# A change to a kernel

A Trainium2 kernel in raw Bass. Each change is traced through the code before it is run; then its result is given, and at the end why.

## The inputs

From the reference program:

~~~python
kernel_name = 'mk_vit_tower_postln_d1_tok_img1024_r4_1daa1b'
~~~

The reference program's inputs, by name, type and shape:

~~~text
x: float32 [32, 256, 64, 2]
L0_tok_log_dt: float32 [256]
L0_tok_inv_A_real: float32 [256, 64]
L0_tok_A_imag: float32 [256, 64]
L0_tok_B_ri: float32 [256, 64, 2]
L0_attn_time_decay: float32 [256]
L0_attn_time_first: float32 [256]
L0_attn_W_tm: float32 [256, 768]
L0_attn_g1: float32 [256]
L0_attn_b1: float32 [256]
L0_attn_tmk: float32 [1, 1, 256]
L0_attn_tmv: float32 [1, 1, 256]
L0_attn_tmr: float32 [1, 1, 256]
L0_attn_W_cm: float32 [256, 1024]
L0_attn_W_cp: float32 [1024, 256]
L0_attn_g2: float32 [256]
L0_attn_b2: float32 [256]
L0_attn_cmk: float32 [1, 1, 256]
L0_attn_cmr: float32 [1, 1, 256]
L0_ffn_w1_w: float32 [1024, 256]
L0_ffn_w1_s: float32 [1024]
L0_ffn_w2_w: float32 [1024, 256]
L0_ffn_w2_s: float32 [1024]
L0_ffn_h1_w: float32 [1024, 1024]
L0_ffn_h1_s: float32 [1024]
L0_ffn_h2_w: float32 [1024, 1024]
L0_ffn_h2_s: float32 [1024]
L0_ffn_w3_w: float32 [256, 1024]
L0_ffn_w3_s: float32 [256]
~~~

## The kernel

This version passes the check below. Parts that the changes do not touch are left out, as marked.

~~~python
from contextlib import ExitStack
import concourse.bass as bass
from concourse import mybir
F32 = mybir.dt.float32
I32 = mybir.dt.int32
F32R = mybir.dt.float32r
ALU = mybir.AluOpType
ACT = mybir.ActivationFunctionType
P = 128
NB = 32
T = 256
C = 256
NS = 64
F = 1024
NT = 8
# ... lines 16 to 18 left out
FT = F // P
LN = CT * NB
# ... lines 21 to 23 left out
QG = 32
HX = QC * 2 * 16
R16 = 16
# ... lines 27 to 29 left out
SIGMOID, LN_EXP, GELU, SILU = 2, 6, 10, 18
SPLIT = 12
PIECE = 1024
NPIECE = 22
RING = 4
# ... lines 35 to 37 left out
for _name, _n in (("w", CT), ("u", CT), ("tmk", CT), ("tmv", CT), ("tmr", CT), ("g1", CT), ("b1", CT),
                  ("g2", CT), ("b2", CT), ("cmk", CT), ("cmr", CT), ("s1", FT), ("s2", FT), ("sh1", FT),
                  ("sh2", FT), ("s3", CT)):
    COLS[_name] = (sum(n for _, n in COLS.values()), _n)
NCOL = sum(n for _, n in COLS.values())
class Line:
    def __init__(self, sem, steps):
        self.sem, self.steps, self.at = sem, steps, 0
    def step(self, name):
        assert self.steps[self.at] == name, (self.steps[self.at], name)
        self.at = (self.at + 1) % len(self.steps)
        return self.sem, 1
    def value(self, name, n):
        return len(self.steps) * n + self.steps.index(name) + 1
def after(eng, line, name, n):
    if not (isinstance(n, int) and n < 0):
        eng.wait_ge(line.sem, line.value(name, n))
def build(nc, c_in, log_dt, a_re, a_im, b_ri, par, w_tm, w_cs, w1, w2, h1, h2, w3, out, tpq, wlo):
    ctx = ExitStack()
    with ctx:
        def sb(name, shape, dt=F32, stack=ctx):
            return stack.enter_context(nc.sbuf_tensor(name, shape, dt))
        def sem(name):
            return ctx.enter_context(nc.semaphore(name))
# ... lines 62 to 64 left out
        W_h1 = sb("W_h1", [P, FT, F], F32R)
        W_h2 = sb("W_h2", [P, FT, F], F32R)
        W_3 = sb("W_3", [P, FT, C], F32R)
# ... lines 68 to 77 left out
        pq = sb("pq", [P, 2, QC, 2, R16])
        cbt = sb("cbt", [P, 2, QC, 2, NB])
        bd = sb("bd", [P, QC, 2, 2 * NB])
        Vr = sb("Vr", [P, QC, C])
        Vi = sb("Vi", [P, QC, C])
        Vt = sb("Vt", [P, 2, C])
# ... lines 84 to 89 stand in the diff
        xpc = sb("xpc", [P, CT, TOK])
        kk = sb("kk", [P, 2, 2, TOK])
        hres = sb("hres", [P, 2, CT, TOK])
        hx = sb("hx", [P, 2, CT, TOK], F32R)
        ha = sb("ha", [P, 3, 2, TOK], F32R)
# ... lines 95 to 98 left out
        flag = sb("flag", [P, NPIECE + 2])
        flag_i = sb("flag_i", [P, 1], I32)
        lo_w = sb("lo_w", [P, C], F32R)
        staging = ExitStack()
        st = sb("st", [P, RING, PIECE], stack=staging)
        staging.close()
        hb = sb("hb", [P, 2, FT, TOK], F32R)
        setup = ExitStack()
        EX = sb("EX", [P, 2, QP], stack=setup)
        EN = sb("EN", [P, 2, QP], stack=setup)
        EQ = sb("EQ", [P, 2, QP], stack=setup)
        EI = sb("EI", [P, 2, QP], I32, stack=setup)
# ... lines 111 to 117 stand in the diff
        rw = sb("rw", [P, LN, W9])
        mw = sb("mw", [P, LN, W9])
        sw = sb("sw", [P, LN, W9])
        aw = sb("aw", [P, LN, W9])
        e1 = sb("e1", [P, 2, LN, W9])
        e2 = sb("e2", [P, 2, LN, W9])
        t3 = sb("t3", [P, LN, W9])
        bank = [ctx.enter_context(nc.psum_tensor(f"bank{i}", [P, 512], F32)) for i in range(8)]
        S_ST, S_CP, S_A, S_G = 4, 5, 6, 7
# ... lines 127 to 133 left out
        def cur(w):
            return w[..., 1:W9]
        def prv(w):
            return w[..., 0:NT]
        def half(w, h):
            return w[:, h * NB:(h + 1) * NB, :]
# ... lines 140 to 145 left out
        def grid(v):
            return v.rearrange("p q (a b) -> p q a b", b=R16)
        def power(q0, ri, s, n=2):
            v = pq[:, ri, q0:q0 + n, s]
            return (v.unsqueeze(3) if s else v.unsqueeze(2)).broadcast_to([P, n, R16, R16])
# ... lines 151 to 157 left out
        lnA = t3[:].rearrange("p l t -> p (l t)")
        hs1, rs1 = lnA[:, 0:TOK], lnA[:, TOK:2 * TOK]
        sq1 = e2[:, 1].rearrange("p l t -> p (l t)")[:, 0:CT * TOK].rearrange("p (c n) -> p c n", c=CT)
# ... lines 161 to 168 left out
        ld_p = [sem(f"ld_p{i}") for i in range(RING)]
        put_l = [sem(f"put_l{i}") for i in range(RING)]
        w_hi = sem("w_hi")
        w_lo = sem("w_lo")
        w_nz = sem("w_nz")
        fl_sum = sem("fl_sum")
# ... lines 175 to 181 stand in the diff
        su_act = sem("su_act")
# ... lines 183 to 195 stand in the diff
        b_act = Line(sem("b_act"), ["sq", "kp0", "kp1", "rp0", "rp1", "lnv", "rstd", "rr", "sq3", "lnv3", "rstd3"])
        b_vec = Line(sem("b_vec"), ["xc", "nt", "nv", "ny", "xn", "xg0", "xg1", "r0", "r1"]
                     + [s for i in range(4) for s in (f"k{2*i}", f"k{2*i+1}", f"q{i}")]
                     + ["rv", "x2", "xc3", "nt3", "nv3", "ny3", "h", "hi", "lo"])
        c_pool = Line(sem("c_pool"), [f"l{u}" for u in range(24)])
        c_pe = Line(sem("c_pe"), ["w0", "w1"] + [s for m in range(2, 8) for s in (f"w{m}", f"k{m-2}")] + ["k6", "k7"]
                    + ["h20", "h21", "h22", "y0", "y1", "y2", "h23"] + [f"y{m}" for m in range(3, 8)])
        c_act = Line(sem("c_act"), [f"s{m}" for m in range(8)] + [f"g1{m}" for m in range(8)]
                     + [f"g2{m}" for m in range(8)])
        c_vec = Line(sem("c_vec"), [s for m in range(8) for s in (f"g{m}", f"i{m}")] + [f"i{u}" for u in range(8, 24)]
                     + ["y0", "y1"])
        d_pool = Line(sem("d_pool"), ["sum", "sum_sq"])
        d_pe = Line(sem("d_pe"), ["mean", "var"])
        d_act = Line(sem("d_act"), ["sq", "lnv", "rstd"])
        d_vec = Line(sem("d_vec"), ["xc", "nt", "nv", "ny", "o"])
# ... lines 211 to 219 left out
        def has(stage, n):
            lag = "ABCD".index(stage)
            return not isinstance(n, int) or 0 <= n - lag < CH
        def more(n):
            return not isinstance(n, int) or n + 1 < CH
        def chunk(dram, n):
            return dram[bass.ds(n, 1)].rearrange("o p x -> (o p) x")
        pieces = []
        for j, (w, W) in enumerate(((w1, W_1), (w2, W_2))):
            for c in range(CT):
                pieces.append((w[:, c], W[:, c],
                               wlo[c:LO_H1:2, :, j * P:(j + 1) * P].rearrange("m p x -> p m x"), P))
        for c in range(FT):
            pieces.append((h1[:, c], W_h1[:, c],
                           wlo[LO_H1 + 4 * c:LO_H1 + 4 * c + 4].rearrange("m p x -> p m x"), C))
        for c in range(FT):
            pieces.append((h2[:, c], W_h2[:, c], wlo[LO_H2 + c:LO_W3:FT].rearrange("m p x -> p m x"), C))
        for j in range(2):
            s = slice(4 * j, 4 * j + 4)
# ... lines 239 to 244 stand in the diff
            if step[0] == "k":
                return [LO_H1 + 4 * int(step[1]) + i for i in range(4)]
            if step[0] == "h":
                return [LO_H2 + 8 * int(step[2]) + c for c in range(FT)]
            return [LO_W3 + int(step[1])]
        low_at, low_list = {}, []
        for step in c_pe.steps:
# ... lines 252 to 255 left out
        def _(eng):
# ... lines 257 to 260 left out
            eng.dma_start(aim[:], a_im).then_inc(ld_w, 16)
            eng.dma_start(bmode[:], b_ri).then_inc(ld_w, 16)
            eng.dma_start(cin[:].rearrange("p q r b -> p (q r b)"), c_in[CH - 1]).then_inc(ld_a, 16)
            eng.dma_start(W_tm[:], w_tm).then_inc(ld_tm, 16)
            for i, g in enumerate((3, 0, 1, 2)):
# ... lines 266 to 273 stand in the diff
                eng.dma_start(cin[:].rearrange("p q r b -> p (q r b)"), chunk(c_in, n)).then_inc(ld_a, 16)
                eng.dma_start(pq[:].rearrange("p r q s l -> p (r q s l)"), chunk(tpq, n)).then_inc(ld_a, 16)
            def load_s(n, i):
                if i >= 2:
                    after(eng, b_pe, f"cp{i - 2}", n)
# ... lines 279 to 284 stand in the diff
                        for j, b in enumerate(low_blocks(step)):
                            pos = low_at[step] + j
                            if not (isinstance(n, int) and NLO * n + pos == 0):
                                eng.wait_ge(lo_used, NLO * n + pos)
                            eng.dma_start(lo_w[:].bitcast(F32), wlo[b]).then_inc(lo_in, 16)
# ... lines 290 to 292 left out
            flag_reg = None
            def stages(n, p):
                nonlocal flag_reg
                if has("A", n) and more(n):
                    load_a(n + 1)
                if has("B", n):
# ... lines 299 to 308 stand in the diff
                    load_s(n - 1, 2)
                if has("C", n):
                    send_low(n - 2, flag_reg, ["h21"])
                if has("B", n):
# ... lines 313 to 316 left out
                if has("C", n):
                    send_low(n - 2, flag_reg, c_pe.steps[c_pe.steps.index("h22"):])
# ... lines 319 to 322 left out
        def _(eng):
# ... lines 324 to 339 left out
            for i in range(NPIECE):
                eng.wait_ge(w_hi, i + 1)
                eng.tensor_tensor(st[:, i % RING], st[:, i % RING], pieces[i][1], ALU.subtract).then_inc(w_lo, 1)
            eng.wait_ge(w_lo, NPIECE)
# ... lines 344 to 346 left out
            did(eng.tensor_tensor(bd[s, 0, 1, NB:], cbt[s, 1, 0, 0], cbt[s, 0, 0, 1], ALU.subtract))
            assert k == BD0_DONE
            def g_modes(n):
                bre = bmode[:, bass.ds(QC * n, QC), 0:1]
                bim = bmode[:, bass.ds(QC * n, QC), 1:2]
                if isinstance(n, int) and n == 0:
# ... lines 353 to 359 left out
                after(eng, a_pe, "tok1", n - 1)
                if isinstance(n, int) and n == 0:
                    eng.wait_ge(su_pe, 1)
                for t in range(2):
# ... lines 364 to 366 left out
                    eng.tensor_tensor(bd[s, :, 1, t * NB:(t + 1) * NB], cbt[s, 1, :, 0], cbt[s, 0, :, 1],
                                      ALU.subtract).then_inc(*g_pool.step(f"bd{2 * t + 1}"))
# ... lines 369 to 371 left out
            def g_re(n, g):
                after(eng, g_vec, f"vw{1 - g}", n - 1 + g)
                if g == 0:
                    after(eng, d_pool, "sum_sq", n - 4)
                if isinstance(n, int) and n == 0:
# ... lines 377 to 381 left out
            def a_sum(n, p):
                after(eng, a_act, "x", n)
                after(eng, a_vec, "y", n - 1)
                if isinstance(n, int) and n == 0:
                    eng.wait_ge(su_vec, A0_DONE)
                eng.tensor_tensor(win1(hs1), cur(half(xw[:, p], 0)), cur(half(xw[:, p], 1)),
                                  ALU.add).then_inc(*a_pool.step("sum"))
            def a_sum_sq(n, p):
# ... lines 390 to 395 stand in the diff
                    eng.wait_ge(su_vec, X1_FIXED)
                after(eng, b_vec, "h", n - 1)
                eng.tensor_tensor(win1(hsB), cur(half(x1w[:, p], 0)), cur(half(x1w[:, p], 1)),
                                  ALU.add).then_inc(*b_pool.step("sum"))
            def b_sum_sq(n, p):
                after(eng, b_act, "sq", n)
                after(eng, b_pe, "mean", n)
                eng.tensor_tensor(hsB, sqB[:, 0], sqB[:, 1], ALU.add).then_inc(*b_pool.step("sum_sq"))
            def b_xx(n, p):
                after(eng, b_vec, "lo", n - 1)
                eng.tensor_tensor(win(x2[:]), cur(xw[:, p]), cur(x1w[:, p]), ALU.add).then_inc(*b_pool.step("xx"))
# ... lines 407 to 414 left out
            def c_low(n, u):
                after(eng, c_vec, f"i{u}", n)
                eng.tensor_tensor(split_to(u, 1), gt[:, u % 2], split_to(u, 0), ALU.subtract).then_inc(*c_pool.step(f"l{u}"))
            def d_sum(n, p):
                after(eng, c_vec, "y1", n)
                after(eng, d_vec, "nv", n - 1)
                eng.tensor_tensor(hs4[:], hres[:, p, 0], hres[:, p, 1], ALU.add).then_inc(*d_pool.step("sum"))
            def d_sum_sq(n, p):
                after(eng, d_act, "sq", n)
                after(eng, d_pe, "mean", n)
                eng.tensor_tensor(hs4[:], sq4[:, 0], sq4[:, 1], ALU.add).then_inc(*d_pool.step("sum_sq"))
# ... lines 426 to 431 left out
            def lows(n, a, b):
                if has("C", n):
                    for u in range(a, b):
                        c_low(n - 2, u)
# ... lines 436 to 441 stand in the diff
                    a_sum(*a)
                if D:
                    d_sum(*d)
                if A and more(n):
# ... lines 446 to 448 left out
                if B:
# ... lines 450 to 453 left out
                if A:
                    a_sum_sq(*a)
                lows(n, 5, 8)
                if A and more(n):
# ... lines 458 to 463 stand in the diff
                    g_re(n + 1, 1)
                    g_im(n + 1, 1)
                lows(n, 16, 18)
                if B:
                    b_sum3(*b)
                lows(n, 18, 20)
                if B:
# ... lines 471 to 474 left out
        def _(eng):
# ... lines 476 to 479 left out
                ins.then_inc(su_act, 1)
            def tables(which):
                eng.add_instruction(mybir.InstLoadActFuncSet(
                    name=nc.get_next_instruction_name(), act_func_set_id=which,
# ... lines 484 to 499 stand in the diff
                if i + RING - 2 < NPIECE:
                    load_piece(i + RING - 2)
# ... lines 502 to 509 stand in the diff
                               bank[S_A][:, 0:2 * 2 * NB].rearrange("p (c t b) -> p c t b", c=2, t=2)[:, :, 1, :], ACT.Copy))
            assert k == X0_DONE
            eng.wait_ge(su_vec, XC0_DONE)
            did(eng.activation(sq1[:, :, 0:NB], xn[:, :, 0:NB], ACT.Square))
# ... lines 514 to 516 left out
            tables(LN_EXP)
# ... lines 518 to 524 left out
            def rstd(line, lnv, rst, n, dst, stat=S_ST):
                eng.activation(dst, bank[stat][:, TOK:2 * TOK], ACT.Ln, bias=eps_c[:, 0:1]).then_inc(*line.step(lnv))
                after(eng, line, lnv, n)
                eng.activation(dst, dst, ACT.Exp, scale=-0.5).then_inc(*line.step(rst))
            def a_x(n, p):
                after(eng, a_act, "rp1", n - 1)
                if isinstance(n, int) and n == 0:
                    eng.wait_ge(su_act, X0_DONE)
                eng.activation(xw[:, p, :, 0], xw[:, 1 - p, :, NT], ACT.Copy).then_inc(*a_act.step("x_slot"))
                after(eng, a_pe, "tok1", n)
                after(eng, b_pool, "xx", n - 2)
                src = bank[S_A][:].rearrange("p (c t b) -> p c t b", c=CT, b=NB)
                dst = cur(xw[:, p]).rearrange("p (c b) t -> p c t b", c=CT)
                eng.activation(dst, src, ACT.Copy).then_inc(*a_act.step("x"))
# ... lines 539 to 541 left out
            def a_prev(n, p):
                after(eng, a_act, "x", n)
                after(eng, a_vec, "ry", n - 1)
                if isinstance(n, int) and n == 0:
                    eng.wait_ge(su_vec, A0_DONE)
                for name, w, tm in (("kp", kw, "tmk"), ("vp", vw, "tmv"), ("rp", rw, "tmr")):
                    for h in range(CT):
                        eng.activation(cur(half(w[:], h)), prv(half(xw[:, p], h)), ACT.Copy,
                                       scale=one_minus(tm, h)).then_inc(*a_act.step(f"{name}{h}"))
            def a_rstd(n, p):
                tables(LN_EXP)
                after(eng, a_pe, "var", n)
                rstd(a_act, "lnv", "rstd", n, rs1)
# ... lines 555 to 561 stand in the diff
                after(eng, a_vec, "mx", n)
                eng.activation(cur(e1[:]), cur(e1[:]), ACT.Exp).then_inc(*a_act.step("ef1"))
                eng.activation(cur(e2[:]), cur(e2[:]), ACT.Exp, scale=-1.0).then_inc(*a_act.step("ef2"))
            def a_sig(n, p):
                after(eng, a_vec, "r1", n)
                eng.activation(cur(rw[:]), cur(rw[:]), ACT.Sigmoid).then_inc(*a_act.step("sig"))
# ... lines 568 to 570 left out
            def b_prev(n, p):
                after(eng, b_vec, "x2", n - 1)
                for h in range(CT):
                    eng.activation(win1(xpc[:, h]), prv(half(x1w[:, p], h)), ACT.Copy,
                                   scale=one_minus("cmk", h)).then_inc(*b_act.step(f"kp{h}"))
                for h in range(CT):
                    eng.activation(win1(rr[:, h]), prv(half(x1w[:, p], h)), ACT.Copy,
                                   scale=one_minus("cmr", h)).then_inc(*b_act.step(f"rp{h}"))
            def b_rstd(n, p):
                after(eng, b_pe, "var", n)
# ... lines 581 to 587 left out
            def b_rstd3(n, p):
                tables(LN_EXP)
# ... lines 590 to 599 left out
            def c_gelu(n, layer, m):
                u = 8 * layer + m
                after(eng, c_pe, "k7" if layer == 1 else f"h2{m // 2}", n)
                gt_free(eng, n, u)
                eng.activation(gt[:, u % 2], bank[m // 2][:, (m % 2) * TOK:(m % 2 + 1) * TOK], ACT.Gelu,
                               scale=col("sh1" if layer == 1 else "sh2", m)).then_inc(*c_act.step(f"g{layer}{m}"))
# ... lines 606 to 610 left out
            def d_rstd(n, p):
                after(eng, d_pe, "var", n)
                rstd(d_act, "lnv", "rstd", n, rs4[:], S_A)
            def stages(n, p):
                A, B, Cc, D = has("A", n), has("B", n), has("C", n), has("D", n)
                a, b, d = (n, p), (n - 1, 1 - p), (n - 3, 1 - p)
                def silu(*tiles):
                    if Cc:
# ... lines 619 to 622 left out
                if Cc:
                    tables(SILU)
                silu(0)
                if B:
# ... lines 627 to 630 left out
                if B:
                    b_prev(*b)
                silu(2, 3)
                if B or D:
                    tables(LN_EXP)
                if B:
# ... lines 637 to 639 left out
                if Cc:
                    tables(SILU)
# ... lines 642 to 650 left out
                if Cc:
                    tables(GELU)
                    for m in range(8):
                        c_gelu(n - 2, 1, m)
                if A or B:
                    tables(SIGMOID)
                if A:
                    a_sig(*a)
                if B:
                    b_sig(*b)
                if A:
                    tables(LN_EXP)
                    a_exp(*a)
                if Cc:
                    tables(GELU)
                    for m in range(4):
                        c_gelu(n - 2, 2, m)
# ... lines 668 to 677 stand in the diff
            k = 0
            def did(ins, then=None):
                nonlocal k
                k += 1
                ins.then_inc(su_vec, 1)
# ... lines 683 to 694 left out
            did(eng.tensor_scalar(EN[:], EN[:], magic, None, ALU.subtract))
# ... lines 696 to 708 left out
            b2, den, num = EQ[:, 0], EQ[:, 1], EN[:, 0]
            did(eng.tensor_tensor(b2, b, b, ALU.mult))
            did(eng.tensor_scalar(EN[:, 1], a, -1.0, 1.0, ALU.mult, ALU.add))
            did(eng.tensor_tensor(den, EN[:, 1], EN[:, 1], ALU.mult))
            did(eng.tensor_tensor(den, den, b2, ALU.add))
            did(eng.scalar_tensor_tensor(num, a, 1.0, EN[:, 1], ALU.add, ALU.mult))
            did(eng.tensor_tensor(num, num, b2, ALU.subtract))
            did(eng.reciprocal(EN[:, 1], den))
            did(eng.tensor_tensor(Z[:, 0, :, 0, 0], num, EN[:, 1], ALU.mult))
            did(eng.scalar_tensor_tensor(Z[:, 1, :, 0, 0], b, 2.0, EN[:, 1], ALU.mult, ALU.mult))
            for j in range(7):
                r0, i0 = Z[:, 0, :, j // 4, j % 4], Z[:, 1, :, j // 4, j % 4]
                r1, i1 = Z[:, 0, :, (j + 1) // 4, (j + 1) % 4], Z[:, 1, :, (j + 1) // 4, (j + 1) % 4]
                did(eng.tensor_tensor(r1, r0, r0, ALU.mult))
                did(eng.tensor_tensor(num, i0, i0, ALU.mult))
# ... lines 724 to 731 stand in the diff
                did(eng.memset(t[:, 1, :, 0], 0.0))
                did(eng.tensor_copy(t[:, :, :, 1], zg[:, :, :, 0]))
                for j in range(1, 4):
                    n = 1 << j
                    re, im = t[:, 0, :, 0:n], t[:, 1, :, 0:n]
                    zr = zg[:, 0, :, j:j + 1].broadcast_to([P, 2 * QG, n])
                    zi = zg[:, 1, :, j:j + 1].broadcast_to([P, 2 * QG, n])
                    did(eng.tensor_tensor(t[:, 0, :, n:2 * n], re, zr, ALU.mult))
                    did(eng.tensor_tensor(zt[:, 0, :, 0:n], im, zi, ALU.mult))
                    did(eng.tensor_tensor(t[:, 0, :, n:2 * n], t[:, 0, :, n:2 * n], zt[:, 0, :, 0:n], ALU.subtract))
                    did(eng.tensor_tensor(t[:, 1, :, n:2 * n], re, zi, ALU.mult))
                    did(eng.tensor_tensor(zt[:, 1, :, 0:n], im, zr, ALU.mult))
                    did(eng.tensor_tensor(t[:, 1, :, n:2 * n], t[:, 1, :, n:2 * n], zt[:, 1, :, 0:n], ALU.add))
# ... lines 745 to 751 stand in the diff
            for w in (e1, e2, kw, vw, rw, mw, sw, aw, t3):
                did(eng.memset(w[:], 0.0))
            did(eng.tensor_tensor(grid(Vr[:, 0:1]), power(QC - 1, 0, 1, 1), power(QC - 1, 0, 0, 1), ALU.mult))
            did(eng.tensor_tensor(grid(Vt[:, 0:1]), power(QC - 1, 1, 1, 1), power(QC - 1, 1, 0, 1), ALU.mult))
            did(eng.tensor_tensor(Vr[:, 0], Vr[:, 0], Vt[:, 0], ALU.subtract))
# ... lines 757 to 766 left out
            did(eng.tensor_tensor(n0, x0, bank[S_ST][:, 0:NB].unsqueeze(1).broadcast_to([P, CT, NB]), ALU.subtract))
# ... lines 768 to 777 left out
            for j, (w, tm) in enumerate(((mw, "tmk"), (aw, "tmv"), (rw, "tmr"))):
                for h in range(CT):
                    dst = half(w[:], h)[:, :, NT]
                    did(eng.tensor_scalar(dst, x0[:, h], one_minus(tm, h), None, ALU.mult))
                    at = (2 * j + h) * NB
                    did(eng.scalar_tensor_tensor(dst, bank[S_A][:, at:at + NB], col(tm, h), dst, ALU.mult, ALU.add))
# ... lines 784 to 790 left out
            def g_re(n, g):
                V = Vr[:, 2 * g:2 * g + 2]
                if g == 0:
                    eng.wait_ge(ld_a, 16 + 32 * (n + 1))
                    after(eng, a_pe, "tok1", n - 1)
                    if isinstance(n, int) and n == 0:
# ... lines 797 to 800 left out
                eng.tensor_tensor(V, V, Vt[:], ALU.subtract).then_inc(*g_vec.step(f"vs{g}"))
# ... lines 802 to 815 left out
            def a_center(n, p):
                after(eng, a_pe, "mean", n)
                after(eng, a_pe, "kvr2", n - 1)
                x = cur(xw[:, p]).rearrange("p (c b) t -> p c b t", c=CT)
                m = win1(bank[S_ST][:, 0:TOK]).unsqueeze(1).broadcast_to([P, CT, NB, NT])
                eng.tensor_tensor(xn[:].rearrange("p c (b t) -> p c b t", t=NT), x, m, ALU.subtract).then_inc(*a_vec.step("xc"))
# ... lines 822 to 829 left out
            def a_mix(n, j):
                name, w, tm = (("k", kw, "tmk"), ("v", vw, "tmv"), ("r", rw, "tmr"))[j]
                after(eng, a_act, "rp1", n)
                after(eng, a_pe, f"kvr{j}", n)
                for h in range(CT):
                    dst = cur(half(w[:], h))
                    eng.scalar_tensor_tensor(dst, win1(bank[GATE[j % 2]][:, h * TOK:(h + 1) * TOK]), col(tm, h), dst,
# ... lines 837 to 839 left out
            def wkv_max(n, p):
                after(eng, a_vec, "x1", n - 1)
                eng.tensor_copy(kw[:, :, 0], mw[:, :, NT]).then_inc(*a_vec.step("mc"))
                after(eng, a_vec, "mc", n)
                eng.tensor_tensor_scan(flat(mw[:]), flat(wdec[:]), flat(kw[:]), 0.0, ALU.add, ALU.max).then_inc(*a_vec.step("m"))
                after(eng, a_vec, "m", n)
# ... lines 846 to 853 stand in the diff
                after(eng, a_vec, "sc", n)
                eng.tensor_tensor_scan(flat(sw[:]), flat(e1[:, 0]), flat(e2[:, 0]), 0.0, ALU.mult, ALU.add).then_inc(*a_vec.step("s"))
            def wkv_bb(n, p):
                after(eng, a_act, "lns", n)
                eng.tensor_tensor(t3[:], t3[:], mw[:], ALU.add).then_inc(*a_vec.step("bb"))
                after(eng, a_vec, "bb", n)
                for i, (name, s) in enumerate((("dl", lambda h: col("w", h)), ("gm", lambda h: negu[:, h:h + 1]))):
                    for h in range(CT):
                        eng.scalar_tensor_tensor(cur(half(e1[:, i], h)), prv(half(t3[:], h)), s(h), cur(half(kw[:], h)),
                                                 ALU.add, ALU.subtract).then_inc(*a_vec.step(f"{name}{h}"))
                after(eng, a_vec, "gm1", n)
                eng.tensor_scalar(cur(e2[:]), cur(e1[:]), 0.0, None, ALU.max).then_inc(*a_vec.step("mn"))
                after(eng, a_vec, "mn", n)
                eng.tensor_scalar(cur(e1[:]), cur(e1[:]), 0.0, None, ALU.min).then_inc(*a_vec.step("mx"))
            def wkv_aa(n, p):
                after(eng, a_act, "ef2", n)
                eng.tensor_tensor(cur(e2[:, 0]), cur(e2[:, 0]), cur(vw[:]), ALU.mult).then_inc(*a_vec.step("ev"))
                eng.tensor_copy(e2[:, 0, :, 0], aw[:, :, NT]).then_inc(*a_vec.step("ac"))
                after(eng, a_vec, "ac", n)
                eng.tensor_tensor_scan(flat(aw[:]), flat(e1[:, 0]), flat(e2[:, 0]), 0.0, ALU.mult, ALU.add).then_inc(*a_vec.step("aa"))
                eng.scalar_tensor_tensor(cur(t3[:]), cur(e1[:, 1]), WKV_EPS, cur(e2[:, 1]), ALU.add, ALU.add).then_inc(*a_vec.step("den"))
            def wkv_num(n, p):
                after(eng, a_vec, "den", n)
                eng.tensor_tensor(cur(e1[:, 1]), cur(e1[:, 1]), prv(aw[:]), ALU.mult).then_inc(*a_vec.step("n1"))
# ... lines 878 to 888 stand in the diff
                eng.tensor_tensor(cur(e1[:, 1]), cur(e1[:, 1]), cur(rw[:]), ALU.mult).then_inc(*a_vec.step("ry"))
                after(eng, a_vec, "ry", n)
                after(eng, b_pool, "xx", n - 2)
                after(eng, b_act, "rp1", n - 2)
                after(eng, a_vec, "x1s", n - 1)
                eng.tensor_tensor(cur(x1w[:, p]), cur(e1[:, 1]), cur(xw[:, p]), ALU.add).then_inc(*a_vec.step("x1"))
                eng.tensor_copy(x1w[:, p, :, 0], x1w[:, 1 - p, :, NT]).then_inc(*a_vec.step("x1s"))
            def b_center(n, p):
                after(eng, b_pe, "mean", n)
                after(eng, b_pe, "cm3", n - 1)
                x = cur(x1w[:, p]).rearrange("p (c b) t -> p c b t", c=CT)
                m = win1(bank[S_ST][:, 0:TOK]).unsqueeze(1).broadcast_to([P, CT, NB, NT])
                eng.tensor_tensor(xn2[:].rearrange("p c (b t) -> p c b t", t=NT), x, m, ALU.subtract).then_inc(*b_vec.step("xc"))
# ... lines 902 to 931 left out
            def b_center3(n, p):
                after(eng, b_pe, "mean3", n)
                after(eng, b_pool, "sum3", n)
                eng.tensor_tensor(x2[:], x2[:], both(bank[S_ST][:, 0:TOK]), ALU.subtract).then_inc(*b_vec.step("xc3"))
            def b_out(n, p):
                after(eng, b_act, "rstd3", n)
                newton(b_vec, n, rsB, hsB, "3")
                if not (isinstance(n, int) and n < 2):
                    eng.wait_ge(put_o[p], 8 * (n - p))
                eng.scalar_tensor_tensor(hres[:, p], x2[:], -0.5, both(rsB), ALU.mult, ALU.mult).then_inc(*b_vec.step("h"))
                after(eng, b_vec, "h", n)
                after(eng, c_pe, "w7", n - 1)
                eng.tensor_copy(hx[:, 0], hres[:, p]).then_inc(*b_vec.step("hi"))
                after(eng, b_vec, "hi", n)
                eng.tensor_tensor(hx[:, 1], hres[:, p], hx[:, 0], ALU.subtract).then_inc(*b_vec.step("lo"))
# ... lines 947 to 953 left out
            def c_high(n, u):
# ... lines 955 to 958 left out
                elif u >= 16:
                    after(eng, c_act, f"g2{m}", n)
                    after(eng, c_pe, f"y{m - 3}" if m >= 3 else "k7", n)
                elif m >= 3:
# ... lines 963 to 971 left out
            def d_center(n, p):
                after(eng, d_pe, "mean", n)
                eng.tensor_tensor(hres[:, p], hres[:, p], both(bank[S_A][:, 0:TOK]), ALU.subtract).then_inc(*d_vec.step("xc"))
# ... lines 975 to 979 left out
            def set_flag():
                eng.wait_ge(w_nz, NPIECE)
                eng.tensor_reduce(flag[:, NPIECE:NPIECE + 1], flag[:, 0:NPIECE], mybir.AxisListType.X,
                                  ALU.max).then_inc(w_nz, 1)
                eng.wait_ge(w_nz, NPIECE + 1)
                eng.tensor_scalar(flag[:, NPIECE:NPIECE + 1], flag[:, NPIECE:NPIECE + 1], 0.0, None,
                                  ALU.not_equal).then_inc(w_nz, 1)
                eng.wait_ge(fl_sum, 1)
                eng.tensor_scalar(flag[:, NPIECE + 1:], bank[S_G][:, 0:1], 0.0, None, ALU.not_equal).then_inc(w_nz, 1)
                eng.wait_ge(w_nz, NPIECE + 3)
                eng.tensor_copy(flag_i[:], flag[:, NPIECE + 1:]).then_inc(fl_set, 1)
# ... lines 991 to 993 left out
            def stages(n, p):
                nonlocal k
                A, B, Cc, D = has("A", n), has("B", n), has("C", n), has("D", n)
                a, b, c, d = (n, p), (n - 1, 1 - p), (n - 2, p), (n - 3, 1 - p)
                def gates(*tiles):
                    if Cc:
                        for m in tiles:
                            c_gate(n - 2, m)
                def highs(*tiles):
# ... lines 1003 to 1011 stand in the diff
                    assert k == X1_FIXED
                gates(0)
                if B:
                    b_center(*b)
# ... lines 1016 to 1019 left out
                if B:
# ... lines 1021 to 1030 left out
                if B:
# ... lines 1032 to 1047 left out
                if B:
# ... lines 1049 to 1053 left out
                if B:
# ... lines 1055 to 1057 left out
                if B:
# ... lines 1059 to 1062 left out
                if B:
                    b_res(*b)
                if A and more(n):
                    g_im(n + 1, 1)
                if A:
                    wkv_num(*a)
                highs(18, 19)
                if B:
# ... lines 1071 to 1081 stand in the diff
                if isinstance(n, int) and n == 1:
                    set_flag()
            iterations(eng, stages)
        @block.tensor
        def _(eng):
# ... lines 1087 to 1106 left out
            def a_tok(n, g):
                if g == 0:
                    if isinstance(n, int) and n == 0:
# ... lines 1110 to 1120 left out
                last.then_inc(*a_pe.step(f"tok{g}"))
            def mean(x, stat=S_ST):
                return mm(bank[stat][:, 0:TOK], mean_w[:], x, True, True)
            def var(x, stat=S_ST):
                return mm(bank[stat][:, TOK:2 * TOK], mean_w[:], x, True, True)
            def b_mean(n, p):
                after(eng, b_pool, "sum", n)
                after(eng, b_vec, "nv3", n - 1)
                if isinstance(n, int) and n == 0:
                    after(eng, a_vec, "nv", 0)
                mean(hsB).then_inc(*b_pe.step("mean"))
            def b_var(n, p):
                after(eng, b_pool, "sum_sq", n)
                var(hsB).then_inc(*b_pe.step("var"))
            def a_mean(n, p):
                after(eng, a_pool, "sum", n)
                after(eng, b_vec, "nv", n - 1)
                mean(hs1).then_inc(*a_pe.step("mean"))
            def a_var(n, p):
                after(eng, a_pool, "sum_sq", n)
                var(hs1).then_inc(*a_pe.step("var"))
            def d_mean(n, p):
                after(eng, d_pool, "sum", n)
                if has("A", n + 3):
                    after(eng, a_act, "x", n + 3)
                if has("B", n + 2):
                    after(eng, b_vec, "k7", n + 1)
                mean(hs4[:], S_A).then_inc(*d_pe.step("mean"))
            def d_var(n, p):
                after(eng, d_pool, "sum_sq", n)
                var(hs4[:], S_A).then_inc(*d_pe.step("var"))
# ... lines 1152 to 1158 left out
            def b_var3(n, p):
                after(eng, b_pool, "sum_sq3", n)
                var(hsB).then_inc(*b_pe.step("var3"))
            def a_kvr(n, p, j):
# ... lines 1163 to 1174 left out
                last.then_inc(*a_pe.step(f"kvr{j}"))
# ... lines 1176 to 1210 left out
            def c_w(n, m):
                if m == 0:
                    after(eng, b_vec, "lo", n)
                    after(eng, c_vec, "y1", n - 1)
                elif m >= 2:
# ... lines 1216 to 1221 left out
                with eng.If(flag_reg):
# ... lines 1223 to 1226 left out
            def c_k(n, m):
# ... lines 1228 to 1230 left out
                todo = [(bank[o // 2][:, (o % 2) * TOK:(o % 2 + 1) * TOK], W_h1[:, m, o * P:(o + 1) * P], ha[:, m % 3, part],
                         m == 0 and o % 2 == 0 and part == 0)
                        for o in range(FT) for part in range(2)]
                for o, w, x, start in todo[:-1]:
                    mm(o, w, x, start, m == 7, skip_group_check=True)
                with eng.If(flag_reg):
                    for i in range(4):
                        low(n, f"k{m}", i, [(bank[i][:, j * TOK:(j + 1) * TOK], lo_w[:, j * P:(j + 1) * P], ha[:, m % 3, 0])
# ... lines 1239 to 1251 stand in the diff
                        low(n, f"h2{i}", c, [(bank[i][:, j * TOK:(j + 1) * TOK], lo_w[:, j * P:(j + 1) * P], hb[:, 0, c])
                                             for j in range(2)])
                o, w, x, _ = todo[-1]
                mm(o, w, x, False, True, skip_group_check=True).then_inc(*c_pe.step(f"h2{i}"))
            def c_y(n, m):
# ... lines 1257 to 1266 left out
                with eng.If(flag_reg):
# ... lines 1268 to 1270 left out
            flag_reg = None
            def stages(n, p):
                nonlocal flag_reg
                A, B, Cc, D = has("A", n), has("B", n), has("C", n), has("D", n)
                a, b, d = (n, p), (n - 1, 1 - p), (n - 3, 1 - p)
                if isinstance(n, int) and n == 2:
                    after(eng, a_vec, "r1", 1)
                    eng.wait_ge(w_nz, NPIECE + 2)
                    mm(bank[S_G][:, 0:1], mean_w[:], flag[:, NPIECE:NPIECE + 1], True, True).then_inc(fl_sum, 1)
                    eng.wait_ge(fl_set, 1)
                    flag_reg = eng.value_load(flag_i[0:1, 0:1], min_val=0, max_val=1)
                def ffn(*steps):
                    if Cc:
                        for step in steps:
                            {"w": c_w, "k": c_k, "h": c_h, "y": c_y}[step[0]](n - 2, int(step[1]))
                ffn("w0")
                if B:
                    b_mean(*b)
                ffn("w1")
                if D:
                    d_mean(*d)
                ffn("w2", "k0", "w3", "k1")
                if B:
# ... lines 1294 to 1296 left out
                ffn("w4", "k2")
                if A:
                    a_mean(*a)
                ffn("w5", "k3", "w6", "k4")
                if A:
                    a_var(*a)
                ffn("w7", "k5", "k6")
                if B:
                    b_cm(n - 1, 0)
                ffn("k7")
# ... lines 1307 to 1311 left out
                if B:
                    b_cm(n - 1, 1)
                    b_cp(n - 1, 0)
                ffn("h0")
                if B:
                    b_cm(n - 1, 2)
                    b_cp(n - 1, 1)
                ffn("h1")
                if B:
                    b_cm(n - 1, 3)
                    b_cp(n - 1, 2)
                    b_cp(n - 1, 3)
# ... lines 1324 to 1331 stand in the diff
                    a_tok(n + 1, 0)
                    a_tok(n + 1, 1)
                ffn("y6", "y7")
            a_tok(0, 0)
# ... lines 1336 to 1351 left out
def kernel(**inputs):
# ... lines 1353 to 1368 left out
    cm = a["L0_attn_W_cm"].reshape(CT, P, FT, P).transpose(2, 1, 0, 3).reshape(FT, P, C)
    cp = a["L0_attn_W_cp"].reshape(FT, P, C)
# ... lines 1371 to 1397 left out
~~~

## The check

Each version is built for the chip and then run in the instruction-level simulator with its race detector on. The run must end, and the outputs must be finite and agree with the reference within bounds. A version can fail by a data race, a semaphore race, a deadlock, NaN or inf, wrong values, a read of memory that it has not written, or a refusal by the build. The simulator fills memory that was never written with NaN and refuses most reads of bytes that still belong to an earlier tile. The race detector takes semaphore waits and drains, with what follows from them, as order. Queue order serves between TensorE's matmuls and transposes, except in the row-tile case below; on another engine it does not order a compute instruction's write after an earlier compute instruction's read, whatever the distance. It also counts as data races, when nothing orders them, two engines on one PSUM bank and 32-partition quadrant, reads included; two matmuls from different row tiles of one tiling mode into one bank and quadrant; and two Pool instructions in which different Q7 cores both read or both write the same 16 partitions, the cores being counted from each operand's start partition. A wait on an engine's compute instruction covers its earlier compute instructions. Most reads of SBUF or PSUM bytes last written under another tensor's name are refused, padding included.

## Change 1, to the kernel above

~~~diff
--- before.py
+++ after.py
@@ -84,6 +84,9 @@
         xn = sb("xn", [P, CT, TOK])
         xw = sb("xw", [P, 2, LN, W9])
         x1w = sb("x1w", [P, 2, LN, W9])
+        staging_b = ExitStack()
+        tg_b = sb("tg_b", [P, 2, QG, 2, R16], stack=staging_b)
+        staging_b.close()
         xn2 = sb("xn2", [P, CT, TOK])
         x2 = sb("x2", [P, CT, TOK])
         rr = sb("rr", [P, CT, TOK])
@@ -111,7 +114,7 @@
         aim = sb("aim", [P, QP], stack=setup)
         Z = sb("Z", [P, 2, QP, 2, 4], stack=setup)
         zt = sb("zt", [P, 2, 2 * QG, 8], stack=setup)
-        tg = sb("tg", [P, 2, QG, 2, R16], stack=setup)
+        tgs = [tg_b, sb("tg", [P, 2, QG, 2, R16], stack=setup)]
         setup.close()
         kw = sb("kw", [P, LN, W9])
         vw = sb("vw", [P, LN, W9])
@@ -175,7 +178,7 @@
         fl_set = sem("fl_set")
         lo_in = sem("lo_in")
         lo_used = sem("lo_used")
-        put_t = sem("put_t")
+        put_t = [sem("put_t0"), sem("put_t1")]
         put_o = [sem("put_o0"), sem("put_o1")]
         su_vec = sem("su_vec")
         su_pool = sem("su_pool")
@@ -183,13 +186,13 @@
         su_pe = sem("su_pe")
         g_pool = Line(sem("g_pool"), ["cb_re", "cb_im", "bd0", "bd1", "bd2", "bd3", "vt0", "vu0", "vt1", "vu1"])
         g_vec = Line(sem("g_vec"), [f"{s}{g}" for g in range(2) for s in ("vr", "vs", "vi", "vw")])
-        a_pool = Line(sem("a_pool"), ["sum", "sum_sq"])
+        a_pool = Line(sem("a_pool"), ["sum", "sum_sq", "d2"])
         a_pe = Line(sem("a_pe"), ["tok0", "tok1", "mean", "var", "kvr0", "kvr1", "kvr2"])
         a_act = Line(sem("a_act"), ["x_slot", "x", "sq", "kp0", "kp1", "vp0", "vp1", "rp0", "rp1", "lnv", "rstd",
                                     "sig", "d1", "d2", "lns", "ef1", "ef2"])
         a_vec = Line(sem("a_vec"), ["xc", "nt", "nv", "ny", "xn", "xg0", "xg1", "k0", "k1", "v0", "v1", "r0", "r1",
-                                    "mc", "m", "d10", "d11", "d2", "sc", "s", "bb", "dl0", "dl1", "gm0", "gm1",
-                                    "mn", "mx", "ev", "ac", "aa", "den", "n1", "n2", "n3", "rec", "y", "ry", "x1", "x1s"])
+                                    "mc", "m", "d10", "d11", "sc", "s", "bb", "dl0", "dl1", "gm0", "gm1",
+                                    "mn", "mx", "ev", "ac", "aa", "den", "n1", "n2", "n3", "rec0", "rec1", "y", "ry", "x1", "x1s"])
         b_pool = Line(sem("b_pool"), ["sum", "sum_sq", "xx", "sum3", "sum_sq3"])
         b_pe = Line(sem("b_pe"), ["mean", "var", "cm0", "cm1", "cp0", "cm2", "cp1", "cm3", "cp2", "cp3",
                                   "mean3", "var3"])
@@ -239,6 +242,8 @@
             pieces.append((w3[:, s].rearrange("p k x -> p (k x)"), W_3[:, s].rearrange("p k x -> p (k x)"),
                            wlo[LO_W3 + 4 * j:LO_W3 + 4 * j + 4].rearrange("m p x -> p m x"), C))
         assert len(pieces) == NPIECE
+        def slot_value(q):
+            return 16 * len(range(q, NPIECE, RING))
         def low_blocks(step):
             if step[0] == "w":
                 return [2 * int(step[1]) + c for c in range(CT)]
@@ -266,8 +271,9 @@
                 eng.wait_ge(su_vec, TG_DONE[i])
                 for ri in range(2):
                     eng.dma_start(tpq[8 * g:8 * g + 8, :, ri * HX:(ri + 1) * HX].rearrange("n p x -> p n x"),
-                                  tg[:, ri].rearrange("p (n q) s r -> p n (q s r)", n=8)).then_inc(put_t, 16)
-            eng.wait_ge(put_t, 128)
+                                  tgs[i % 2][:, ri].rearrange("p (n q) s r -> p n (q s r)", n=8)).then_inc(put_t[i % 2], 16)
+            for q in range(2):
+                eng.wait_ge(put_t[q], 64)
             def load_a(n):
                 after(eng, g_pool, "vu1", n - 1)
                 after(eng, g_vec, "vw1", n - 1)
@@ -279,6 +285,21 @@
                 else:
                     after(eng, b_pe, f"cp{i + 2}", n - 1)
                 eng.dma_start(wcs[:, i % 2].rearrange("p m x -> p (m x)"), w_cs[i]).then_inc(ld_s[i % 2], 16)
+            def all_low():
+                def store(i):
+                    eng.wait_ge(w_lo, NPIECE + i + 1)
+                    dst, wid = pieces[i][2:]
+                    eng.dma_start(dst, st[:, i % RING].rearrange("p (m x) -> p m x", x=wid)).then_inc(put_l[i % RING], 16)
+                with eng.If(flag_reg):
+                    for i in range(NPIECE):
+                        if i >= RING:
+                            eng.wait_ge(put_l[i % RING], 16 * (i // RING))
+                        eng.dma_start(st[:, i % RING], pieces[i][0]).then_inc(ld_p[i % RING], 16)
+                        if i:
+                            store(i - 1)
+                    store(NPIECE - 1)
+                    for q in range(RING):
+                        eng.wait_ge(put_l[q], slot_value(q))
             def send_low(n, flag_reg, steps):
                 with eng.If(flag_reg):
                     for step in steps:
@@ -299,10 +320,9 @@
                     load_s(n - 1, 0)
                     load_s(n - 1, 1)
                 if isinstance(n, int) and n == 2:
-                    for q in range(RING):
-                        eng.wait_ge(put_l[q], 16 * len(range(q, NPIECE, RING)))
                     eng.wait_ge(fl_set, 1)
                     flag_reg = eng.value_load(flag_i[0:1, 0:1], min_val=0, max_val=1)
+                    all_low()
                 if has("C", n):
                     send_low(n - 2, flag_reg, c_pe.steps[:c_pe.steps.index("h21")])
                 if has("B", n):
@@ -390,6 +410,9 @@
                 after(eng, a_act, "sq", n)
                 after(eng, a_pe, "mean", n)
                 eng.tensor_tensor(hs1, sq1[:, 0], sq1[:, 1], ALU.add).then_inc(*a_pool.step("sum_sq"))
+            def a_d2(n, p):
+                after(eng, a_vec, "m", n)
+                eng.tensor_tensor(cur(e2[:, 0]), cur(kw[:]), cur(mw[:]), ALU.subtract).then_inc(*a_pool.step("d2"))
             def b_sum(n, p):
                 after(eng, a_vec, "x1s", n)
                 if isinstance(n, int) and n == CH - 1:
@@ -436,6 +459,12 @@
             def stages(n, p):
                 A, B, D = has("A", n), has("B", n), has("D", n)
                 a, b, d = (n, p), (n - 1, 1 - p), (n - 3, 1 - p)
+                if isinstance(n, int) and n == 2:
+                    eng.wait_ge(fl_set, 1)
+                    with eng.If(eng.value_load(flag_i[0:1, 0:1], min_val=0, max_val=1)):
+                        for i in range(NPIECE):
+                            eng.wait_ge(ld_p[i % RING], slot_value(i % RING) + 16 * (i // RING + 1))
+                            eng.tensor_tensor(st[:, i % RING], st[:, i % RING], pieces[i][1], ALU.subtract).then_inc(w_lo, 1)
                 if B:
                     b_sum(*b)
                 if A:
@@ -458,6 +487,8 @@
                     g_re(n + 1, 0)
                     g_im(n + 1, 0)
                 lows(n, 8, 16)
+                if A:
+                    a_d2(*a)
                 if B:
                     b_xx(*b)
                 if A and more(n):
@@ -484,16 +515,13 @@
                     engine=mybir.EngineType.Activation, ins=[], outs=[]))
             def load_piece(i):
                 if i >= RING:
-                    eng.wait_ge(put_l[i % RING], 16 * (i // RING))
                     eng.wait_ge(w_nz, i - RING + 1)
                 eng.dma_start(st[:, i % RING], pieces[i][0]).then_inc(ld_p[i % RING], 16)
-            def low_out(i):
+            def any_low(i):
                 eng.wait_ge(w_lo, i + 1)
                 if i:
                     eng.wait_ge(w_nz, i)
                 eng.activation(junk, st[:, i % RING], ACT.Abs, accum_out=flag[:, i:i + 1]).then_inc(w_nz, 1)
-                dst, wid = pieces[i][2:]
-                eng.dma_start(dst, st[:, i % RING].rearrange("p (m x) -> p m x", x=wid)).then_inc(put_l[i % RING], 16)
             for i in range(RING - 2):
                 load_piece(i)
             for i in range(NPIECE):
@@ -502,8 +530,8 @@
                 eng.wait_ge(ld_p[i % RING], 16 * (i // RING + 1))
                 eng.activation(pieces[i][1], st[:, i % RING], ACT.Copy).then_inc(w_hi, 1)
                 if i >= 1:
-                    low_out(i - 1)
-            low_out(NPIECE - 1)
+                    any_low(i - 1)
+            any_low(NPIECE - 1)
             xw0 = xw[:, 1, :, NT]
             eng.wait_ge(su_pe, 1)
             did(eng.activation(xw0.rearrange("p (c b) -> p c b", c=CT),
@@ -555,7 +583,7 @@
             def a_exp(n, p):
                 after(eng, a_vec, "d11", n)
                 eng.activation(cur(e1[:, 0]), cur(e1[:, 0]), ACT.Exp).then_inc(*a_act.step("d1"))
-                after(eng, a_vec, "d2", n)
+                after(eng, a_pool, "d2", n)
                 eng.activation(cur(e2[:, 0]), cur(e2[:, 0]), ACT.Exp).then_inc(*a_act.step("d2"))
                 after(eng, a_vec, "s", n)
                 eng.activation(t3[:], sw[:], ACT.Ln, bias=eps_c[:, 1:2]).then_inc(*a_act.step("lns"))
@@ -668,10 +696,14 @@
                 if B:
                     b_sq3(*b)
                 if Cc:
-                    for m in range(4, 8):
+                    for m in range(4, 6):
                         c_gelu(n - 2, 2, m)
                 if B:
                     b_rstd3(*b)
+                if Cc:
+                    tables(GELU)
+                    for m in range(6, 8):
+                        c_gelu(n - 2, 2, m)
             iterations(eng, stages)
         @block.vector
         def _(eng):
@@ -724,8 +756,9 @@
                 did(eng.tensor_tensor(r1, r1, num, ALU.subtract))
                 did(eng.scalar_tensor_tensor(i1, r0, 2.0, i0, ALU.mult, ALU.mult))
             for i, g in enumerate((3, 0, 1, 2)):
-                if i:
-                    eng.wait_ge(put_t, 32 * i)
+                tg = tgs[i % 2]
+                if i >= 2:
+                    eng.wait_ge(put_t[i % 2], 32)
                 t = tg[:].rearrange("p r q s l -> p r (q s) l")
                 zg = Z[:, :, g * QG:(g + 1) * QG].rearrange("p r q s j -> p r (q s) j")
                 did(eng.memset(t[:, 0, :, 0], 1.0))
@@ -745,7 +778,8 @@
                 assert k == TG_DONE[i], (i, k)
                 if i == 0:
                     did(eng.tensor_copy(pq[:, :, QC - 1], tg[:, :, QG - 1]))
-            eng.wait_ge(put_t, 128)
+            for q in range(2):
+                eng.wait_ge(put_t[q], 64)
             did(eng.memset(wdec[:, :, 0], NEG_INF))
             for h in range(CT):
                 did(eng.tensor_copy(half(wdec[:], h)[:, :, 1:W9], col("w", h).unsqueeze(2).broadcast_to([P, NB, NT])))
@@ -846,8 +880,6 @@
                 for h in range(CT):
                     eng.scalar_tensor_tensor(cur(half(e1[:, 0], h)), prv(half(mw[:], h)), col("w", h), cur(half(mw[:], h)),
                                              ALU.add, ALU.subtract).then_inc(*a_vec.step(f"d1{h}"))
-                after(eng, a_pe, "var", n)
-                eng.tensor_tensor(cur(e2[:, 0]), cur(kw[:]), cur(mw[:]), ALU.subtract).then_inc(*a_vec.step("d2"))
                 eng.tensor_copy(e2[:, 0, :, 0], sw[:, :, NT]).then_inc(*a_vec.step("sc"))
             def wkv_sum(n, p):
                 after(eng, a_act, "d2", n)
@@ -878,11 +910,12 @@
                 eng.tensor_tensor(cur(e2[:, 1]), cur(e2[:, 1]), cur(vw[:]), ALU.mult).then_inc(*a_vec.step("n2"))
                 after(eng, a_vec, "n2", n)
                 eng.tensor_tensor(cur(e1[:, 1]), cur(e1[:, 1]), cur(e2[:, 1]), ALU.add).then_inc(*a_vec.step("n3"))
-            def wkv_rec(n, p):
+            def wkv_rec(n, h):
                 after(eng, a_vec, "den", n)
-                eng.reciprocal(cur(t3[:]), cur(t3[:])).then_inc(*a_vec.step("rec"))
+                w = cur(half(t3[:], h))
+                eng.reciprocal(w, w).then_inc(*a_vec.step(f"rec{h}"))
             def wkv_out(n, p):
-                after(eng, a_vec, "rec", n)
+                after(eng, a_vec, "rec1", n)
                 eng.tensor_tensor(cur(e1[:, 1]), cur(e1[:, 1]), cur(t3[:]), ALU.mult).then_inc(*a_vec.step("y"))
                 after(eng, a_act, "sig", n)
                 after(eng, a_vec, "y", n)
@@ -1003,9 +1036,6 @@
                     if Cc:
                         for u in tiles:
                             c_high(n - 2, u)
-                if isinstance(n, int) and n == 2:
-                    for q in range(RING):
-                        eng.wait_ge(put_l[q], 16 * len(range(q, NPIECE, RING)))
                 if isinstance(n, int) and n == CH:
                     after(eng, a_vec, "x1s", CH - 1)
                     did(eng.tensor_copy(x1w[:, 1, :, NT], x1_first[:]))
@@ -1071,11 +1101,12 @@
                     b_center3(*b)
                 highs(20, 21)
                 if A:
-                    wkv_rec(*a)
+                    wkv_rec(n, 0)
+                if B:
+                    b_out(*b)
                 highs(22, 23)
-                if B:
-                    b_out(*b)
-                if A:
+                if A:
+                    wkv_rec(n, 1)
                     wkv_out(*a)
                 if Cc:
                     c_res(*c)
@@ -1239,13 +1270,15 @@
                                             for j in range(2)])
                 o, w, x, _ = todo[-1]
                 mm(o, w, x, False, m == 7, skip_group_check=True).then_inc(*c_pe.step(f"k{m}"))
-            def c_h(n, i):
+            def c_h(n, i, between=None):
                 after(eng, c_act, f"g1{2 * i + 1}", n)
                 todo = [(bank[i][:, j * TOK:(j + 1) * TOK], W_h2[:, c, (2 * i + j) * P:(2 * i + j + 1) * P], hb[:, part, c], c)
                         for j in range(2) for c in range(FT) for part in range(2)]
                 for q, (o, w, x, c) in enumerate(todo[:-1]):
                     if i == 0 and q < 2 * FT and q % 2 == 0:
                         after(eng, c_pool, f"l{8 + c}", n)
+                    if q == 2 * FT and between:
+                        between()
                     mm(o, w, x, q == 0, False, skip_group_check=True)
                 with eng.If(flag_reg):
                     for c in range(FT):
@@ -1324,8 +1357,10 @@
                 ffn("h2")
                 if B:
                     b_mean3(*b)
-                ffn("y0", "y1", "y2", "h3")
-                if B:
+                ffn("y0", "y1", "y2")
+                if Cc:
+                    c_h(n - 2, 3, (lambda: b_var3(*b)) if B else None)
+                elif B:
                     b_var3(*b)
                 ffn("y3", "y4", "y5")
                 if A and more(n):
~~~

### Trace

1. Hunks in order.
- `tg_b` (2·32·2·16·4 = 8192 B) is allocated and released before `xn2`. `tgs` pairs it with the old `tg`, and `put_t` becomes two semaphores.
- `a_pool` gains "d2" and `a_vec` loses it. "rec" becomes "rec0", "rec1".
- `slot_value` is new. Sync stores `tgs[i % 2]`, and `all_low` reloads pieces into `st` and writes `wlo` under `If(flag_reg)`.
- Pool gets `a_d2` and a second conditional subtraction pass.
- Activation loses the low-part stores and the `put_l` wait. `a_exp` waits on Pool, and the last gelus split around `b_rstd3`.
- Vector alternates `tgs`, loses d2 with its `var` wait, loses the `put_l` waits, halves the reciprocal and moves `b_out` up.
- PE calls `b_var3` inside `c_h(n-2, 3)`.

2. `tgs`. Round i=0 uses `tg_b`, i=1 `tg`, i=2 `tg_b`, i=3 `tg`. Each round sends two DMAs, so its semaphore gains 32. At i=2 Vector waits `put_t[0] >= 32`. Can round 2's DMAs supply part of that? They wait for `TG_DONE[2]`, later than the wait, so only round 0 counts. At i=3, `put_t[1] >= 32` works alike. Finals are 64 and 64, which both closing loops ask for. `did` is called the same number of times, so the asserts on `k` stand. The copy into `pq` at i=0 reads `tg[:, :, QG - 1]`, now `tg_b`, written in that round.

3. Who else holds `tg_b`'s bytes? `xn2`, `x2`, `rr` and `xpc` follow it at 2·256·4 = 2048 B each, exactly 8192 B. They serve stage B. `b_prev` writes `xpc` and `rr` from stage n=1, and `b_xx` writes `x2` there. Vector passes both `put_t >= 64` waits before making the values that XC0_DONE, A0_DONE and everything later depend on. `junk`, the Abs output, is defined in a left-out line. It needs 1024 elements, and none of those four tensors holds more than 512 fp32. Left-out aliases cannot be settled further.

4. First weight pass. Iteration i of Activation loads piece i+2, and `load_piece` waits `w_nz >= i-1`, the Abs of piece i-2, the slot's previous tenant. Trip 2: piece 4 into slot 0 waits `w_nz >= 1`, which `any_low(0)` gave in trip 1. Trip 19: piece 21 into slot 1 waits `w_nz >= 18`, covering Abs of piece 17. Abs waits `w_lo`, so Pool's in-place subtraction and the Activation copy before it are finished. No DMA reads the slot any longer, so dropping `put_l` leaves no reader uncovered.

5. Second pass. 22 pieces over 4 slots give `slot_value` = 96, 96, 80, 80. Piece 0 is awaited at 96+16 = 112, piece 3 at 80+16 = 96, piece 21 at 96+96 = 192. The slot-1 total is 6+6 loads, 192. Sync loads 0, loads 1, stores 0, loads 2, stores 1, loads 3, stores 2, then for piece 4 waits `put_l[0] >= 16`. Store 0 is already issued, so no cycle arises. Stores wait `w_lo >= 23+i`, and Pool's first 22 increments are older than `fl_set`. `put_l` starts at zero, since the first pass no longer uses it, and ends at `slot_value`.

6. Can Sync and Pool block each other, or `set_flag`? Vector's `set_flag` closes stage 1 and needs `fl_sum`. PE issues that at the start of stage 2, needing r1(1) and the end of its own stage 1, whose g(2) inputs Pool issues in its stage 1. Pool waits on `fl_set` only on entering stage 2, so nothing in stage 1 depends on it. Sync's earlier `load_a(3)` waits for vu1 and vw1 of chunk 2, also stage-1 work. Both engines read the same `flag_i`, so both take the same branch.

7. `st` lies under `hb` (both 16384 B), and Vector's `put_l` wait is gone. Can `hb` be written too soon? With the flag set, `hb` is first written by highs for u=8, after g10, after k7. k7 needs low blocks that Sync sends only after every `put_l` wait. The unseen `low` must wait `lo_in` for the passing kernel's protocol to hold. With the flag clear no second pass touches `st`, and Vector itself waited `w_nz >= NPIECE`. The read of `wlo` in `send_low` follows the same `put_l` waits. Nothing wrote `hb` before `st` is reloaded under its own name.

8. Pool d2. It reads `kw` and `mw`, and writes columns 1..8 of `e2[:, 0]`, all in SBUF, legal for Pool. It waits for m(n). That covers mc, k0, k1 and the previous chunk's aa scan, which read the old e2. Vector's `sc` writes only column 0. Activation's exp waits `a_pool` d2, and `wkv_sum` waits that exp, so later writes of `kw` (after ry) and `mw` come behind Pool's reads. The lost `var` wait: Vector already passed `a_rstd`, which waits for var, through its newton steps. `sq1` sits in `e2[:, 1]`, a different half.

9. Could d2's place on Pool deadlock? It stands behind `g_re(n+1, 0)`, `g_im(n+1, 0)` and l8..l15. Gelu 15 precedes `a_exp` on Activation, so i13 must already precede `wkv_sum` on Vector. Whether i14, i15 and vector's g(n+1,0) do too lies in left-out lines of `stages`. The printed lines show no cycle, but this is the weakest place.

10. Activation and PE reorder. Gelus 20 and 21 need h22, then `b_rstd3` needs var3, then gelus 22 and 23 need h23. PE runs y0..y2, half of h3, var3, the rest of h3. var3 needs sum_sq3, which needs sq3, issued before gelu 20. Nothing there waits on gelu 22. `b_rstd3` loads LN_EXP, and `tables(GELU)` restores the set after it. The step orders of `c_act` and `b_act` are unchanged.

11. PSUM at that point. At q=16 of 32 var3 writes bank 4 while bank 3's group is open, and the Trainium skill's page "PSUM — Partial Sum Buffer" limits `first_mm` clearing to one bank, so h3 survives. Vector's read of bank 4 in xc3 precedes sq3, hence var3. Activation's Ln on bank 4 then runs beside h3 on bank 3, separate banks. For n=1 the `elif B` branch issues var3, and with C but no B `between` is None.

12. Vector tail. Order is highs 20 and 21, rec0, `b_out`, highs 22 and 23, rec1, `wkv_out`. rstd3 sits before gelu 22 on Activation, so `b_out` before high 22 matches. c_high(22) waits y3, which follows h3. rec0 and rec1 cover disjoint halves of t3 after den. `wkv_out` waits rec1, covering rec0, and the next `a_sum` on t3 waits y. The hx and hres guards move with `b_out`.

13. Weighing: no printed line yields a failure. The riskiest new access is the reload of `st` under `hb`, closed by the final `put_l` waits ahead of `send_low`. The residual doubt is d2 behind Pool's lows, where a deadlock would have to come from unseen Vector order. The forecast is a pass.

Verdict before the run: it passes the check (chance of passing: 76 in 100).

### Result

The version passed the check.

## Why change 1 passed

A near version failed with a semaphore race:

~~~text
SemaphoreRace: DVE (I-5232) waits for semaphore $120 put_t >= 32, which can be met by SP (I-61) (incremented it to 16), SP (I-62) (incremented it to 32) and also by SP (I-62) (incremented it to 32), SP (I-64) (incremented it to 48): on hardware the wait may pass after either.
~~~

From that version to this one:

~~~diff
--- before.py
+++ after.py
@@ -179,5 +179,5 @@
         lo_in = sem("lo_in")
         lo_used = sem("lo_used")
-        put_t = sem("put_t")
+        put_t = [sem("put_t0"), sem("put_t1")]
         put_o = [sem("put_o0"), sem("put_o1")]
         su_vec = sem("su_vec")
@@ -272,6 +272,7 @@
                 for ri in range(2):
                     eng.dma_start(tpq[8 * g:8 * g + 8, :, ri * HX:(ri + 1) * HX].rearrange("n p x -> p n x"),
-                                  tgs[i % 2][:, ri].rearrange("p (n q) s r -> p n (q s r)", n=8)).then_inc(put_t, 16)
-            eng.wait_ge(put_t, 128)
+                                  tgs[i % 2][:, ri].rearrange("p (n q) s r -> p n (q s r)", n=8)).then_inc(put_t[i % 2], 16)
+            for q in range(2):
+                eng.wait_ge(put_t[q], 64)
             def load_a(n):
                 after(eng, g_pool, "vu1", n - 1)
@@ -758,5 +759,5 @@
                 tg = tgs[i % 2]
                 if i >= 2:
-                    eng.wait_ge(put_t, 32 * (i - 1))
+                    eng.wait_ge(put_t[i % 2], 32)
                 t = tg[:].rearrange("p r q s l -> p r (q s) l")
                 zg = Z[:, :, g * QG:(g + 1) * QG].rearrange("p r q s j -> p r (q s) j")
@@ -778,5 +779,6 @@
                 if i == 0:
                     did(eng.tensor_copy(pq[:, :, QC - 1], tg[:, :, QG - 1]))
-            eng.wait_ge(put_t, 128)
+            for q in range(2):
+                eng.wait_ge(put_t[q], 64)
             did(eng.memset(wdec[:, :, 0], NEG_INF))
             for h in range(CT):
~~~

The change lets Vector fill the next table buffer while earlier stores are still running. Rounds 0 and 2 use `tg_b`, rounds 1 and 3 the old `tg`. At i=2 the stores of rounds 0 and 1 can both be in flight, but only round 0's two stores read the buffer about to be overwritten.

The near version waited `put_t >= 32` there on one semaphore. Its message says I-61 and I-62 could meet the wait, and so could I-62 and I-64. I-61 and I-62 are likely round 0's stores and I-64 round 1's first.

The passing version increments `put_t[i % 2]` and waits `eng.wait_ge(put_t[i % 2], 32)`. Before that wait at i=2, only round 0's two stores can raise `put_t[0]`, because round 2's stores wait `TG_DONE[2]`, which Vector reaches later. The value 32 is thus the full total of those two. At i=3 the same holds for `put_t[1]`, and both closing loops ask for 64.

The race itself comes from the message. The skill page on DMA gives the chip rule: two DMAs in flight that share one semaphore can let a wait pass early, so each in-flight slot needs its own. The kernel before the change was protected by `put_t, 32 * i`, which waited for every earlier store before the next round.

The trace in hindsight. The forecast was right. Step 2 decided it: it asked whether a later round's DMAs can supply part of the 32 and closed that with `TG_DONE[2]`. It did not say that a shared semaphore would fail through round 1's stores. The recounts hold: 96, 96, 80, 80 for `slot_value`; 112, 96 and 192 in the second pass; 16384 B for `st` and for `hb`; q=16 of 32 for var3. Step 3's `junk`, step 7's `low`, step 8's newton steps and step 9's Vector order rested on left-out lines. The pass settles, for the simulator, the deadlock doubt of step 9 and the overlap doubt of step 3, and that of step 7 only for the branch that the run took.

To carry over. When a single buffer fed to DMA stores becomes two alternating ones, check that each reuse wait counts the stores of its own buffer, and that every store on its semaphore that it does not count is ordered after the wait or after the stores that it counts.
